# A change to a kernel

A Trainium2 kernel in Tile for eight cores. Each change is traced through the code before it is run; then its result is given, and at the end why.

## The inputs

From the reference program:

~~~python
kernel_name = 'mk_perceiver_d1_seqx_r4_7192e1'
~~~

The reference program's inputs, by name, type and shape, before any split over the cores:

~~~text
x: bfloat16 [8, 64, 256]
ctx_1024: bfloat16 [8, 1601, 256]
L0_xattn_Wq: bfloat16 [256, 256]
L0_xattn_bq: bfloat16 [256]
L0_xattn_Wk: bfloat16 [256, 256]
L0_xattn_bk: bfloat16 [256]
L0_xattn_Wv: bfloat16 [256, 256]
L0_xattn_bv: bfloat16 [256]
L0_xattn_Wo: bfloat16 [256, 256]
L0_xattn_bo: bfloat16 [256]
L0_attn_Wq: bfloat16 [256, 256]
L0_attn_bq: bfloat16 [256]
L0_attn_Wk: bfloat16 [256, 256]
L0_attn_bk: bfloat16 [256]
L0_attn_Wv: bfloat16 [256, 256]
L0_attn_bv: bfloat16 [256]
L0_ffn_centroids: bfloat16 [8, 256]
L0_ffn_routing_bias: bfloat16 [8]
L0_ffn_Wfc_r: bfloat16 [8, 1024, 256]
L0_ffn_Wproj_r: bfloat16 [8, 256, 1024]
L0_ffn_Wfc_sh: bfloat16 [2, 1024, 256]
L0_ffn_Wproj_sh: bfloat16 [2, 256, 1024]
~~~

## The kernel

This version passes the check below.

~~~python
import contextlib
import concourse.bass as bass
import concourse.tile as tile
from concourse import mybir
F32 = mybir.dt.float32
BF16 = mybir.dt.bfloat16
ACT = mybir.ActivationFunctionType
OP = mybir.AluOpType
AX = mybir.AxisListType
ALL = ("core_a", "core_b", "hbm")
GROUP = [list(range(8))]
def input_shard_spec():
    return {
        "x": (ALL, None, None),
        "ctx_1024": (ALL, None, None),
        "L0_ffn_Wfc_r": (ALL, None, None),
        "L0_ffn_Wproj_r": (ALL, None, None),
        "L0_ffn_Wfc_sh": ("core_a", ("core_b", "hbm"), None),
        "L0_ffn_Wproj_sh": ("core_a", None, ("core_b", "hbm")),
    }
def kernel(tc, ins, outs):
    nc = tc.nc
    with (
        tc.sbuf_pool(name="c", bufs=1) as cp,
        tc.sbuf_pool(name="w", bufs=2) as wp,
        tc.psum_pool(name="tp", bufs=4) as tpp,
        tc.psum_pool(name="st", bufs=1) as stp,
        tc.psum_pool(name="mm", bufs=2) as mmp,
    ):
        cnt = [0]
        def sb(shape, dt=BF16, name=None):
            cnt[0] += 1
            n = name or f"t{cnt[0]}"
            return cp.tile(shape, dt, name=n, tag=n)
        xall = [sb([128, 2, 8, 32], name=f"xall{k}") for k in range(2)]
        wcol = sb([128, 4, 1], F32, name="wcol")
        yin = [sb([128, 256], name=f"yin{t}") for t in range(4)]
        fin = {t: sb([16, 8, 256], name=f"fin{t}") for t in (2, 3)}
        fin2 = sb([32, 8, 256], name="fin01")
        order = {mybir.EngineType.PE, mybir.EngineType.Activation, mybir.EngineType.DVE, mybir.EngineType.Pool}
        with tc.manual_schedule(engines=order), contextlib.ExitStack() as later:
            body(tc, nc, ins, outs[0], later, sb, wp, tpp, stp, mmp, xall, wcol, yin, fin, fin2)
def body(tc, nc, ins, out, later, sb, wp, tpp, stp, mmp, xall, wcol, yin, fin, fin2):
    te, ve, se, gp, sy = nc.tensor, nc.vector, nc.scalar, nc.gpsimd, nc.sync
    vcopy = ve.tensor_copy
    scopy = se.copy
    cnt = [0]
    def pt(pool, tag, dt=F32):
        cnt[0] += 1
        return pool.tile([128, 512 if dt == F32 else 1024], dt, name=f"{tag}{cnt[0]}", tag=tag)
    def tpt():
        return pt(tpp, "tp", BF16)
    def mmt():
        return pt(mmp, "mm")
    ident = sb([128, 128], name="ident")
    ve.memset(ident[:], 1.0)
    causal = sb([128, 64], name="causal")
    ve.memset(causal[:], 0.0)
    warm = sb([128, 512], name="warm")
    ve.memset(warm[:, 0:256], 0.0)
    ve.memset(warm[:, 256:512], 0.0)
    bq1 = sb([64, 256], name="bq1")
    def ld(eng, t, key):
        eng.dma_start(out=t[:], in_=ins[key][:, :].rearrange("(k p) d -> p k d", p=128))
    def wt(name):
        return sb([128, 2, 256], name=name)
    ctx = ins["ctx_1024"][0]
    cn = sb([128, 13, 256], name="cn")
    def ldctx(eng, j):
        eng.dma_start(out=cn[:, 4 * j : 4 * j + 3, :],
                      in_=ctx[384 * j : 384 * j + 384, :].rearrange("(p n) d -> p n d", n=3))
    xs = sb([64, 256], name="xs")
    Wq1, WkT, WvT, Wo1, Wq2, Wk2, Wv2T = (wt(n) for n in ("Wq1", "WkT", "WvT", "Wo1", "Wq2", "Wk2", "Wv2T"))
    ld(se, Wq1, "L0_xattn_Wq")
    se.preload_act_table_set("natural_log_exp_and_others")
    cT = sb([128, 2, 13, 128], name="cT")
    sy.dma_start(out=xs[:], in_=ins["x"][0])
    sy.dma_start_transpose(out=WkT[:], in_=ins["L0_xattn_Wk"][:, :])
    ldctx(sy, 1)
    sy.dma_start_transpose(out=cT[:, :, 7:13, :].rearrange("p k c q -> p k (c q)"), in_=ctx[768:1536, :])
    ldctx(gp, 0)
    gp.dma_start(out=bq1[:], in_=ins["L0_xattn_bq"][:].partition_broadcast(64))
    gp.affine_select(out=ident[:], in_=ident[:], pattern=[[-1, 128]], compare_op=OP.is_equal,
                     fill=0.0, base=0, channel_multiplier=1)
    gp.affine_select(out=causal[:], in_=causal[:], pattern=[[-1, 64]], compare_op=OP.is_ge,
                     fill=-1e30, base=0, channel_multiplier=1)
    gp.dma_start(out=cn[0:65, 3, :], in_=ctx[1536:1601, :])
    bvb, xst, bos = sb([64, 256], name="bvb"), sb([128, 128], name="xst"), sb([128, 128], name="bos")
    bias, cent, rbr = sb([2, 256], name="bias"), sb([8, 256], name="cent"), sb([64, 8], name="rbr")
    xsb = sb([128, 128], F32, name="xsb")
    ld(gp, Wo1, "L0_xattn_Wo")
    gp.dma_start(out=bias[0:1, :], in_=ins["L0_xattn_bv"][:].unsqueeze(0))
    gp.dma_start(out=bias[1:2, :], in_=ins["L0_attn_bq"][:].unsqueeze(0))
    gp.dma_start(out=xst[:], in_=ins["x"][0].rearrange("q (h c) -> h q c", h=2))
    gp.dma_start(out=bos[:], in_=ins["L0_xattn_bo"][:].rearrange("(h c) -> h c", h=2).unsqueeze(1).to_broadcast([2, 64, 128]))
    gp.dma_start(out=cent[:], in_=ins["L0_ffn_centroids"][:, :])
    sy.dma_start_transpose(out=WvT[:], in_=ins["L0_xattn_Wv"][:, :])
    ld(sy, Wq2, "L0_attn_Wq")
    ld(sy, Wk2, "L0_attn_Wk")
    for lo in (768, 1152):
        sy.dma_start(out=cn[:, lo // 128 + 1 : lo // 128 + 4, :], in_=ctx[lo : lo + 384, :].rearrange("(n p) d -> p n d", p=128))
    Wf = sb([128, 10, 256], name="Wf")
    Wp = sb([128, 2, 1280], name="Wp")
    wfr = ins["L0_ffn_Wfc_r"][0].rearrange("(k p) d -> p k d", p=128)
    sy.dma_start(out=Wf[:, 0:4, :], in_=wfr[:, 0:4, :])
    gp.dma_start(out=Wf[:, 8:10, :], in_=ins["L0_ffn_Wfc_sh"][0].rearrange("(k p) d -> p k d", p=128))
    sy.dma_start_transpose(out=Wv2T[:], in_=ins["L0_attn_Wv"][:, :])
    sy.dma_start(out=rbr[:], in_=ins["L0_ffn_routing_bias"][:].partition_broadcast(64))
    ones = sb([128, 128], name="ones")
    ve.memset(ones[:], 1.0)
    onec = sb([128, 1], name="onec")
    ve.memset(onec[:], 1.0)
    eps1 = sb([128, 1], F32, name="eps1")
    ve.memset(eps1[:], 1e-5)
    oT, P2T, bS = sb([128, 2, 192], name="oT"), sb([64, 192], name="P2T"), sb([128, 2, 192], name="bS")
    for t in (oT, P2T, bS):
        ve.memset(t[:], 0.0)
    tgt = sb([64, 8], F32, name="tgt")
    ve.memset(tgt[:], 9.0)
    id64 = ident[0:64, 0:64]
    nm2 = sb([128, 1], name="nm2")
    ve.memset(nm2[:], 0.0)
    x2F = sb([128, 2, 64], F32, name="x2F")
    ra = sb([128, 1], name="ra")
    ve.memset(ra[:], 0.0)
    sel = sb([128, 4, 128], name="sel")
    def flat(t):
        return t.rearrange("p k t -> p (k t)")
    def tr(srcs, t=None):
        t = t or tpt()
        off = 0
        for s in srcs:
            p, f = s.shape
            te.transpose(t[0:f, off : off + p], s, ident[0:p, 0:p])
            off += p
        return t
    class LN:
        def __init__(self, src, n):
            self.src, self.n = src, n
            self.r = ra
            self.xc, self.xcT = sb([64, 256], name=n + "xc"), sb([128, 2, 64], name=n + "xcT")
        def rsqrt(self, v, add, scale):
            self.lv, self.std = sb([64, 1], F32, name=self.n + "lv"), sb([64, 1], F32, name=self.n + "std")
            se.activation(out=self.lv[:], in_=v, func=ACT.Ln, scale=scale, bias=add)
            se.activation(out=self.std[:], in_=self.lv[:], func=ACT.Exp, scale=0.5)
            se.activation(out=self.r[0:64, :], in_=self.lv[:], func=ACT.Exp, scale=-0.5)
        def center(self):
            ve.tensor_scalar(out=self.xc[:], in0=self.src, scalar1=self.mean, scalar2=None, op0=OP.subtract)
        def stats(self):
            st, mv = sb([64, 6], F32, name=self.n + "st"), sb([64, 2], F32, name=self.n + "mv")
            ve.bn_stats(out=st[:], in_=self.src)
            ve.bn_aggr(out=mv[:], in_=st[:])
            self.mean = mv[:, 0:1]
            self.rsqrt(mv[:, 1:2], eps1[0:64, :], 1.0)
            self.center()
        def transpose(self):
            self.t = tr([self.xc[:, k * 128 : k * 128 + 128] for k in range(2)])
        def evac(self):
            vcopy(out=flat(self.xcT[:]), in_=self.t[:, 0:128])
        def spread(self):
            self.p = mmt()
            te.matmul(self.p[:, 0:64], lhsT=self.r[:].to_broadcast([128, 128]), rhs=ident[:, 0:64], start=True, stop=True)
    def dup(t):
        return t.unsqueeze(1).to_broadcast([t.shape[0], 2, 64])
    def halves(out, left, right, rhs, start, stop):
        for h, w in enumerate((left, right)):
            te.matmul(out, lhsT=w, rhs=rhs[:, h, :], start=start and h == 0, stop=stop and h == 1,
                      skip_group_check=True)
    class LNS:
        def __init__(self, n):
            self.xc, self.xf = sb([128, 128], name=n + "xc"), sb([128, 129], F32, name=n + "xf")
            self.xcT, self.xT = sb([128, 2, 64], name=n + "xcT"), sb([128, 2, 64], name=n + "xT")
            self.sq, self.ss = sb([128, 128], name=n + "sq"), sb([128, 1], name=n + "ss")
            self.lv, self.rb = sb([128, 65], F32, name=n + "lv"), sb([128, 64], name=n + "rb")
            self.r = sb([128, 1], F32, name=n + "r")
        def rows(self, out, p, rz, base):
            n = out.shape[1]
            ve.scalar_tensor_tensor(out=out, in0=p[:, 0:n], scalar=rz, in1=base[:, 0:n], op0=OP.mult, op1=OP.add)
        def square(self):
            with nc.allow_low_precision("rounded as 1 / std is"):
                se.activation(out=self.sq[:], in_=self.xc[:], func=ACT.Square, accum_out=self.ss[:])
        def transpose(self):
            self.t = tr([self.xc[:]])
        def evac(self):
            vcopy(out=flat(self.xcT[:]), in_=self.t[:, 0:128])
        def spread(self, v, start=True, stop=True):
            if start:
                self.p = mmt()
            te.matmul(self.p[:, 0:64], lhsT=v[:].to_broadcast([128, 128]), rhs=pairs[:, 0:64], start=start, stop=stop,
                      skip_group_check=True)
        def columns(self, p, c, vs):
            self.c = p[:, c : c + 1]
            for n, v in enumerate(vs):
                te.matmul(self.c, lhsT=pairs[:], rhs=v[:], start=n == 0, stop=n == len(vs) - 1, skip_group_check=True)
        def rsqrt(self, bias):
            se.activation(out=self.lv[:, 0:64], in_=self.p[:, 0:64], func=ACT.Ln, scale=1.0 / 256, bias=bias)
            se.activation(out=self.rb[:], in_=self.lv[:, 0:64], func=ACT.Exp, scale=-0.5)
        def rsqrt_column(self, bias):
            se.activation(out=self.lv[:, 64:65], in_=self.c, func=ACT.Ln, scale=1.0 / 256, bias=bias)
            se.activation(out=self.r[:], in_=self.lv[:, 64:65], func=ACT.Exp, scale=-0.5)
        def scale(self):
            ve.tensor_tensor(out=self.xT[:], in0=self.xcT[:], in1=dup(self.rb[:]), op=OP.mult)
        def scale_part(self, k, part):
            ve.tensor_tensor(out=self.xT[:, k, part], in0=self.xcT[:, k, part], in1=self.rb[:, part], op=OP.mult)
    stB = pt(stp, "stB")
    stA = pt(stp, "stA")
    for _ in range(6):
        te.matmul(stB[:], lhsT=warm[:, 0:128], rhs=warm[:], start=True, stop=True)
    ve.memset(stA[64:128, 192:256], -1e30)
    nm = sb([128, 1], name="nm")
    ve.memset(nm[:], 0.0)
    def ctx_T(j, k):
        return tr([cn[:, 4 * j + a, k * 128 : k * 128 + 128] for a in range(3)])
    def ctx_evac(j, k, t, eng):
        eng(out=flat(cT[:, k, 4 * j : 4 * j + 3, :]), in_=t[:, 0:384])
    def scores(c):
        kp = 65 if c == 3 else 128
        s = stA[0:kp, c * 64 : c * 64 + 64] if c < 4 else stC[:, (c - 4) * 64 : (c - 4) * 64 + 64] if c < 7 else stB[:, (c - 7) * 64 : (c - 7) * 64 + 64]
        for k in range(2):
            te.matmul(s, lhsT=cT[:, k, c, 0:kp], rhs=AT[:, k, :], start=k == 0 and c in (0, 4, 7), stop=k == 1,
                      skip_group_check=True)
    Wvo, M2 = sb([128, 2, 2, 129], name="Wvo"), wt("M2")
    ln1 = LN(xs[:], "a")
    rbq = sb([128, 64], name="rbq")
    QT, AT = sb([128, 2, 64], name="QT"), sb([128, 2, 64], name="AT")
    ln1.stats()
    idf = sb([128, 128], F32, name="idf")
    vcopy(out=idf[:], in_=ident[:])
    pairs = sb([128, 128], name="pairs")
    for h in range(2):
        rows = slice(64 * h, 64 * h + 64)
        vcopy(out=pairs[rows].rearrange("p (a q) -> p a q", a=2),
                       in_=ident[rows, rows].unsqueeze(1).to_broadcast([64, 2, 64]))
    ln1.transpose()
    t0a = ctx_T(0, 0)
    stds = sb([64, 64], name="stds")
    ve.tensor_scalar(out=stds[:], in0=ident[0:64, 0:64], scalar1=ln1.std[:], scalar2=None, op0=OP.mult)
    ln1.evac()
    ctx_evac(0, 0, t0a, vcopy)
    ln1.spread()
    scopy(out=rbq[:], in_=ln1.p[:, 0:64])
    pq = mmt()
    for o in range(2):
        for i in range(2):
            te.matmul(pq[:, o * 64 : o * 64 + 64], lhsT=Wq1[:, i, o * 128 : o * 128 + 128], rhs=ln1.xcT[:, i, :],
                      start=i == 0 and o == 0, stop=False, skip_group_check=True)
    for o in range(2):
        te.matmul(pq[:, o * 64 : o * 64 + 64], lhsT=bq1[:, o * 128 : o * 128 + 128], rhs=stds[:],
                  start=False, stop=True, skip_group_check=True)
    ve.tensor_scalar(out=flat(QT[:]), in0=pq[:, 0:128], scalar1=1.0 / 16, scalar2=None, op0=OP.mult)
    t0b = ctx_T(0, 1)
    ctx_evac(0, 1, t0b, scopy)
    t4 = tpt()
    for k in range(2):
        te.transpose(t4[:, k * 128 : k * 128 + 65], cn[0:65, 3, k * 128 : k * 128 + 128], ident[0:65, 0:65])
    vcopy(out=cT[:, :, 3, 0:65], in_=t4[:, 0:256].rearrange("p (k c) -> p k c", k=2)[:, :, 0:65])
    pa = mmt()
    for i in range(2):
        for o in range(2):
            te.matmul(pa[:, i * 64 : i * 64 + 64], lhsT=WkT[:, o, i * 128 : i * 128 + 128], rhs=QT[:, o, :],
                      start=o == 0, stop=o == 1)
    t1b = ctx_T(1, 1)
    t1a = ctx_T(1, 0)
    ve.tensor_tensor(out=AT[:], in0=pa[:, 0:128].rearrange("p (k q) -> p k q", k=2), in1=dup(rbq[:]), op=OP.mult)
    ctx_evac(1, 0, t1a, vcopy)
    ctx_evac(1, 1, t1b, scopy)
    bT = sb([128, 2, 4], name="bT")
    stC = mmt()
    for c in range(13):
        scores(c)
    mx = sb([128, 2, 64], name="mx")
    mxb = sb([128, 64], name="mxb")
    ve.reduce_max(out=mx[:, 0, :], in_=stA[:, 0:256].rearrange("p (t q) -> p q t", q=64), axis=AX.X)
    ve.reduce_max(out=mxb[:], in_=stC[:, 0:192].rearrange("p (t q) -> p q t", q=64), axis=AX.X)
    ve.reduce_max(out=mx[:, 1, :], in_=stB[:, 0:384].rearrange("p (t q) -> p q t", q=64), axis=AX.X)
    ve.tensor_tensor(out=mx[:, 0, :], in0=mx[:, 0, :], in1=mxb[:], op=OP.max)
    gp.dma_start(out=Wf[:, 4:8, :], in_=wfr[:, 4:8, :])
    WfT = sb([128, 10, 2, 128], name="WfT")
    WpT = sb([128, 10, 256], name="WpT")
    def fill_f(g):
        t = tr([Wf[:, 2 * g + a, k * 128 : k * 128 + 128] for a in range(2) for k in range(2)])
        return lambda eng=scopy: eng(out=WfT[:, 2 * g : 2 * g + 2].rearrange("p j k f -> p (j k f)"), in_=t[:, 0:512])
    def fill_p(g, t=None):
        t = tr([Wp[:, k, (2 * g + a) * 128 : (2 * g + a) * 128 + 128] for a in range(2) for k in range(2)], t)
        return lambda eng=scopy: eng(out=WpT[:, 2 * g : 2 * g + 2].rearrange("p j d -> p (j d)"), in_=t[:, 0:512])
    def keep_warm(n, tag="stA"):
        d = pt(stp, tag)
        for _ in range(n):
            te.matmul(d[:, 0:256], lhsT=warm[:, 0:128], rhs=warm[:, 0:256], start=True, stop=True)
    tb = tpt()
    for k in range(2):
        te.transpose(tb[:, 4 * k : 4 * k + 2], bias[:, k * 128 : k * 128 + 128], ident[0:2, 0:2])
    junk = sb([128, 256], name="junk")
    def row_sum(out, src, acc):
        se.activation(out=out, in_=src, func=ACT.Copy, accum_out=acc)
    sw, nwm = sb([128, 2], F32, name="sw"), sb([128, 2], F32, name="nwm")
    wom = sb([128, 2], name="wom")
    row_sum(junk[:], Wo1[:, 0, :], sw[:, 0:1])
    scopy(out=bT[:, :, 0:2], in_=tb[:, 0:8].rearrange("p (k b) -> p k b", k=2)[:, :, 0:2])
    scopy(out=bS[:, :, 64:128], in_=bT[:, :, 0:1].to_broadcast([128, 2, 64]))
    row_sum(junk[:], Wo1[:, 1, :], sw[:, 1:2])
    se.mul(wom[:], sw[:], -1.0 / 256)
    cT8 = sb([128, 2, 8], F32, name="cT8")
    V2 = sb([64, 2, 129], name="V2")
    V2f, sv, mv2 = sb([64, 256], F32, name="V2f"), sb([64, 1], F32, name="sv"), sb([64, 1], F32, name="mv2")
    pv = [mmt(), None]
    def pv_fold(i):
        for o in range(2):
            te.matmul(pv[i][:, 0:256], lhsT=WvT[:, o, i * 128 : i * 128 + 128],
                      rhs=Wo1[:, o, :], start=o == 0, stop=o == 1)
    pM = [None, None]
    def fold(i):
        for o in range(2):
            te.matmul(pM[i][:, 0:256], lhsT=Wq2[:, o, i * 128 : i * 128 + 128],
                      rhs=Wk2[:, o, :], start=o == 0, stop=o == 1)
    px = pt(tpp, "tp")
    pv_fold(0)
    tm = tpt()
    for h in (1, 0):
        te.transpose(tm[0:64, 128 * h : 128 * h + 128], mx[:, h, :], ident[:])
    ve.reduce_max(out=nm[0:64, :], in_=tm[0:64, 0:256], axis=AX.X, negate=True)
    sxb, sxp = sb([128, 1], F32, name="sxb"), sb([128, 2], name="sxp")
    ve.scalar_tensor_tensor(out=xsb[:], in0=xst[:], scalar=1.0, in1=bos[:], op0=OP.mult, op1=OP.add, accum_out=sxb[:])
    swb = sb([128, 2], name="swb")
    gp.tensor_copy(out=swb[:], in_=sw[:])
    gp.tensor_copy(out=sxp[:, 0:1], in_=sxb[:])
    gp.tensor_tensor(out=sxp[:, 1:2], in0=sxb[:], in1=sxp[:, 0:1], op=OP.subtract)
    for o in range(2):
        halves(px[:, 0:128], bS[:, o, 64:192], bS[:, o, 0:128], Wo1[:, o, :].rearrange("p (h c) -> p h c", h=2), o == 0, o == 1)
    pv[1] = pt(tpp, "tp")
    pv_fold(1)
    for i in range(2):
        for o in range(2):
            te.matmul(pv[0][:, 256 + i : 257 + i], lhsT=WvT[:, o, i * 128 : i * 128 + 128], rhs=wom[:, o : o + 1],
                      start=o == 0, stop=o == 1)
    scopy(out=nwm[:], in_=pv[0][:, 256:258])
    def center(i):
        se.activation(out=Wvo[:, i, :, 0:128], in_=pv[i][:, 0:256].rearrange("p (h c) -> p h c", h=2), func=ACT.Identity,
                      bias=nwm[:, i : i + 1])
    gp.tensor_scalar(out=Wvo[:, :, :, 128], in0=nwm[:].unsqueeze(2).to_broadcast([128, 2, 2]), scalar1=-1.0, scalar2=None,
                     op0=OP.mult)
    gp.dma_start(out=bvb[:], in_=ins["L0_attn_bv"][:].partition_broadcast(64))
    PT = sb([128, 15, 64], name="PT")
    def at(c):
        return c if c < 7 else c + 1
    xbc = sb([128, 129], F32, name="xbc")
    for s, lo, hi in ((stA, 0, 3), (stA, 3, 4), (stC, 4, 7), (stB, 7, 13)):
        base, n = (64 * 3, 65) if lo == 3 else (0, 128)
        te.matmul(s[0:n, base : base + (hi - lo) * 64], lhsT=nm[:].to_broadcast([128, n]),
                  rhs=ident[:, 0:64].unsqueeze(1).to_broadcast([128, hi - lo, 64]),
                  start=False, stop=True, skip_group_check=True)
    for i in range(2):
        te.matmul(px[:, 128:129], lhsT=pairs[:], rhs=sxp[:, i : i + 1], start=i == 0, stop=False, skip_group_check=True)
    for o in range(2):
        te.matmul(px[:, 128:129], lhsT=bT[:, o, 0:1].to_broadcast([128, 128]), rhs=swb[:, o : o + 1], start=False,
                  stop=o == 1, skip_group_check=True)
    pM[0] = pt(tpp, "tp")
    fold(0)
    ve.tensor_scalar(out=Wvo[:, 1, :, 0:128], in0=pv[1][:, 0:256].rearrange("p (h c) -> p h c", h=2), scalar1=nwm[:, 1:2],
                     scalar2=None, op0=OP.add)
    parts = ((0, 4), (4, 7), (7, 10), (10, 13))
    for lo, hi in parts:
        s, base = (stA, 0) if lo < 4 else (stC, 4) if lo < 7 else (stB, 7)
        se.activation(out=PT[:, at(lo) : at(lo) + hi - lo, :].rearrange("p t q -> p (t q)"), in_=s[:, (lo - base) * 64 : (hi - base) * 64],
                      func=ACT.Exp)
    center(0)
    po = [mmt(), pt(tpp, "tp")]
    def pv_mm(k, c):
        kp = 65 if c == 3 else 128
        te.matmul(po[k][:, 0:64], lhsT=cn[0:kp, c, k * 128 : k * 128 + 128], rhs=PT[0:kp, at(c), :], start=c == 0, stop=c == 12)
    with nc.allow_low_precision("summed again over the partitions in fp32"):
        ve.reduce_sum(out=PT[:, 7, :], in_=PT[:, 0:7, :].rearrange("p t q -> p q t"), axis=AX.X)
    ve.tensor_scalar(out=xbc[:, 128:129], in0=px[:, 128:129], scalar1=1.0 / 256, scalar2=None, op0=OP.mult)
    ve.scalar_tensor_tensor(out=xbc[:, 0:128], in0=px[:, 0:128], scalar=xbc[:, 128:129], in1=xsb[:], op0=OP.subtract, op1=OP.add)
    gp.tensor_copy(out=PT[:, 14, :], in_=PT[:, 7, :])
    gp.dma_start(out=Wp[:, :, 0:1024], in_=ins["L0_ffn_Wproj_r"][0].rearrange("(k p) f -> p k f", p=128))
    gp.dma_start(out=Wp[:, :, 1024:1280], in_=ins["L0_ffn_Wproj_sh"][0].rearrange("(k p) f -> p k f", p=128))
    for lo, hi in parts:
        for k in range(2):
            for c in range(lo, hi):
                pv_mm(k, c)
    for k in range(2):
        scopy(out=oT[:, k, 64:128], in_=po[k][:, 0:64])
    se.mul(M2[:, 0, :], pM[0][:, 0:256], 1.0 / 16)
    pz = pt(stp, "stB")
    for i in range(7):
        te.matmul(pz[:, 0:1], lhsT=PT[:, 7 + i : 9 + i, :].rearrange("p t q -> p (t q)"), rhs=onec[:], start=i == 0, stop=i == 6)
    rz = sb([128, 1], F32, name="rz")
    ve.reciprocal(out=rz[:], in_=pz[:, 0:1])
    px1 = mmt()
    for k in range(2):
        halves(px1[:, 0:129], oT[:, k, 64:192], oT[:, k, 0:128], Wvo[:, k], k == 0, k == 1)
    pM[1] = pt(tpp, "tp")
    fold(1)
    cc = later.enter_context(
        tc.collective(replica_groups=GROUP, shared_outs=[t[:] for t in [*xall, wcol, *yin, *fin.values(), fin2]], sems=10))
    ln2 = LNS("b")
    ln2.rows(ln2.xc[:], px1, rz[:], xbc)
    ln2.square()
    se.mul(M2[:, 1, :], pM[1][:, 0:256], 1.0 / 16)
    ln2.rows(ln2.xf[:], px1, rz[:], xbc)
    pu = pt(stp, "stA")
    for k in range(2):
        for o in range(2):
            te.matmul(pu[:, k : k + 1], lhsT=Wk2[:, o, k * 128 : k * 128 + 128], rhs=bT[:, o, 1:2],
                      start=o == 0, stop=o == 1)
    u2 = sb([128, 2], name="u2")
    f0 = fill_f(0)
    ln2.transpose()
    f1 = fill_f(1)
    ln2.evac()
    ve.tensor_scalar(out=u2[:], in0=pu[:, 0:2], scalar1=1.0 / 16, scalar2=None, op0=OP.mult)
    ln2.spread(ln2.ss)
    ln2.columns(ln2.p, 64, [ln2.ss])
    se.activation(out=ln2.lv[:], in_=ln2.p[:, 0:65], func=ACT.Ln, scale=1.0 / 256, bias=eps1[:])
    se.activation(out=ln2.rb[:], in_=ln2.lv[:, 0:64], func=ACT.Exp, scale=-0.5)
    se.activation(out=ln2.r[:], in_=ln2.lv[:, 64:65], func=ACT.Exp, scale=-0.5)
    pU = mmt()
    for k in range(2):
        for i in range(2):
            te.matmul(pU[:, k * 64 : k * 64 + 64], lhsT=M2[:, i, k * 128 : k * 128 + 128],
                      rhs=ln2.xcT[:, i, :], start=i == 0, stop=i == 1)
    f0()
    pV = pt(stp, "stA")
    for i in range(2):
        te.matmul(pV[0:64, 0:256], lhsT=ln2.xcT[:, i, :], rhs=Wv2T[:, i, :], start=i == 0, stop=i == 1)
    A2T = sb([128, 2, 64], name="A2T")
    ln2.scale()
    ve.tensor_tensor(out=A2T[:], in0=pU[:, 0:128].rearrange("p (k q) -> p k q", k=2), in1=dup(ln2.rb[:]), op=OP.mult)
    ve.scalar_tensor_tensor(out=V2f[:], in0=pV[0:64, 0:256], scalar=ln2.r[0:64, :], in1=bvb[:], op0=OP.mult, op1=OP.add,
                            accum_out=sv[:])
    f1()
    tb = tpt()
    for k in range(2):
        te.transpose(tb[:, 8 * k : 8 + 8 * k], cent[:, k * 128 : k * 128 + 128], ident[0:8, 0:8])
    scopy(out=flat(cT8[:]), in_=tb[:, 0:16])
    ps2, pst = mmt(), pt(stp, "stB")
    te.matmul(ps2[0:64, 0:64], lhsT=ident[:, 0:64], rhs=causal[:], start=True, stop=False)
    te.matmul(pst[0:64, 0:64], lhsT=causal[:], rhs=ident[:, 0:64], start=True, stop=False)
    for k in range(2):
        te.matmul(ps2[0:64, 0:64], lhsT=u2[:, k : k + 1].to_broadcast([128, 64]), rhs=ln2.xT[:, k, :], start=False, stop=False)
    for k in range(2):
        te.matmul(ps2[0:64, 0:64], lhsT=A2T[:, k, :], rhs=ln2.xT[:, k, :], start=False, stop=k == 1)
    for k in range(2):
        te.matmul(pst[0:64, 0:64], lhsT=ln2.xT[:, k, :], rhs=u2[:, k : k + 1].to_broadcast([128, 64]), start=False, stop=False)
    for k in range(2):
        te.matmul(pst[0:64, 0:64], lhsT=ln2.xT[:, k, :], rhs=A2T[:, k, :], start=False, stop=False)
    ve.reduce_max(out=nm2[0:64, :], in_=ps2[0:64, 0:64], axis=AX.X, negate=True)
    ve.tensor_scalar(out=mv2[:], in0=sv[:], scalar1=1.0 / 256, scalar2=None, op0=OP.mult)
    vcopy(out=V2[:, :, 128], in_=mv2[:].to_broadcast([64, 2]))
    ve.tensor_scalar(out=V2[:, :, 0:128], in0=V2f[:].rearrange("p (h c) -> p h c", h=2), scalar1=mv2[:], scalar2=None,
                     op0=OP.subtract)
    te.matmul(pst[0:64, 0:64], lhsT=nm2[:].to_broadcast([128, 64]), rhs=ident[:, 0:64], start=False, stop=True)
    f2 = fill_f(2)
    rz2 = sb([128, 1], F32, name="rz2")
    se.activation(out=P2T[:, 64:128], in_=pst[0:64, 0:64], func=ACT.Exp)
    f2()
    pr2 = mmt()
    for h in range(2):
        te.matmul(pr2[:, 0:1], lhsT=P2T[:, 64 - 64 * h : 192 - 64 * h], rhs=onec[0:64, :],
                  start=h == 0, stop=h == 1)
    zs, ez = sb([128, 1], F32, name="zs"), sb([128, 1], name="ez")
    vcopy(out=zs[:], in_=pr2[:, 0:1])
    ve.reciprocal(out=rz2[:], in_=pr2[:, 0:1])
    se.activation(out=ez[:], in_=zs[:], func=ACT.Square, scale=(128 * 1e-5) ** 0.5)
    pZ = mmt()
    halves(pZ[:, 0:129], P2T[:, 64:192], P2T[:, 0:128], V2, True, True)
    f3 = fill_f(3)
    f4 = fill_f(4)
    ln3 = LNS("c")
    ve.scalar_tensor_tensor(out=ln3.xc[:], in0=ln2.xf[:, 0:128], scalar=pr2[:, 0:1], in1=pZ[:, 0:128], op0=OP.mult, op1=OP.add)
    ln3.rows(ln3.xf[:], pZ, rz2[:], ln2.xf)
    ln3.square()
    rawb = sb([64, 8], F32, name="rawb")
    ln3.transpose()
    ln3.evac()
    f3(vcopy)
    f4(vcopy)
    ln3.spread(ez, stop=False)
    p1 = fill_p(1, pt(stp, "stA", BF16))
    ln3.spread(ln3.ss, start=False)
    px3 = pt(stp, "stB")
    ln3.columns(px3, 128, [ez, ln3.ss])
    te.matmul(px3[:, 0:128], lhsT=ln3.xf[:, 0:128], rhs=idf[:], start=True, stop=True)
    ln3.rsqrt(0.0)
    ln3.rsqrt_column(0.0)
    r3, r3h, r31 = sb([128, 1], F32, name="r3"), sb([64, 1], F32, name="r3h"), sb([128, 1], F32, name="r31")
    dum = sb([1, 1], F32, name="dum")
    se.activation(out=dum[:], in_=ln3.r[0:1, :], func=ACT.Gelu)
    p0 = fill_p(0, mmp.tile([128, 1024], BF16, name="p0", tag="mm"))
    for k in range(2):
        for h in range(2):
            half = slice(32 * h, 32 * h + 32)
            ln3.scale_part(k, half)
            sem = cc.sems[(0, 6, 7, 7)[2 * k + h]]
            inc = cc.remote_dma_broadcast_einops(xall[k][:, h], ln3.xT[:, k, half], remote_sem=sem,
                                                 repeat="R p c -> S p R c")
            if k == 0:
                cc.wait_inc(sem, inc, acquire=[xall[k][:, h]])
    cc.wait_inc(cc.sems[7], 2 * inc, acquire=[xall[1][:]])
    vcopy(out=flat(x2F[:]), in_=px3[:, 0:128])
    p4 = fill_p(4)
    p4(vcopy)
    p2 = fill_p(2)
    p2(vcopy)
    p0(vcopy)
    p3 = fill_p(3)
    pr = pt(stp, "stB")
    for k in range(2):
        te.matmul(pr[0:64, 0:8], lhsT=x2F[:, k, :], rhs=cT8[:, k, :], start=k == 0, stop=k == 1)
    gp.tensor_tensor(out=r3[:], in0=ln3.r[:], in1=zs[:], op=OP.mult)
    gp.tensor_scalar(out=r3h[:], in0=r3[0:64, :], scalar1=0.5, scalar2=None, op0=OP.mult)
    gp.tensor_scalar(out=r31[:], in0=r3[:], scalar1=1.0, scalar2=None, op0=OP.add)
    p1()
    ve.scalar_tensor_tensor(out=rawb[:], in0=pr[0:64, 0:8], scalar=r3[0:64, :], in1=rbr[:], op0=OP.mult, op1=OP.add)
    p3(vcopy)
    gp.memset(sel[:].rearrange("p t a -> p (t a)"), 0.0)
    th1, th2, th3 = (sb([64, 8], F32, name=f"th{i}") for i in range(3))
    m8, rep, mask, mth, hw, comb = (sb([64, 8], F32, name=n) for n in ("m8", "rep", "mask", "mth", "hw", "comb"))
    st1, nt = sb([64, 1], F32, name="st1"), sb([64, 1], F32, name="nt")
    xr = sb([64, 256], F32, name="xr")
    xhl = [sb([128, 256], name=f"xhl{i}") for i in range(2)]
    for t in xhl:
        gp.memset(t[64:128, :], 0.0)
    hT = sb([128, 10, 4, 8, 16], name="hT")
    psh = [pt(stp, "stA"), pt(stp, "stB")]
    order = [8, 9, 0, 1, 2, 3, 4, 5, 6, 7]
    ph = {}
    def hrow(j, t4):
        return hT[:, j, t4].rearrange("p r q -> p (r q)")
    def shared(t4, n):
        te.matmul(psh[t4 // 2][:, t4 % 2 * 256 : t4 % 2 * 256 + 256], lhsT=hrow(8 + n, t4), rhs=WpT[:, 8 + n, :],
                  start=n == 0, stop=n == 1)
    def ffn1(n, k, half=None):
        if k == 0 and not half:
            ph[n] = tpp.tile([128, 512], F32, name=f"ph{n}", tag="tp")
        for h in range(2) if half is None else (half,):
            te.matmul(ph[n][:, 256 * h : 256 * h + 256], lhsT=WfT[:, order[n], k, :], rhs=xall[k][:, h],
                      start=k == 0 and h == 0, stop=k == 1, skip_group_check=True)
    def gelu(n):
        se.activation(out=hT[:, order[n]].rearrange("p (h t) r q -> p h r t q", h=2),
                      in_=ph[n][:].rearrange("p (h r t q) -> p h r t q", h=2, r=8, t=2), func=ACT.Gelu)
    for half in range(2):
        for n in range(3):
            ffn1(n, 0, half)
    for n in range(3):
        ffn1(n, 1)
        gelu(n)
        if n == 0:
            xrs = sb([128, 128], F32, name="xrs")
            ve.tensor_scalar(out=xrs[:], in0=ln3.xf[:, 0:128], scalar1=r31[:], scalar2=ln3.xf[:, 128:129], op0=OP.mult, op1=OP.add)
            for h in range(2):
                gp.dma_start(out=xr[:, 128 * h : 128 * h + 128], in_=xrs[64 * h : 64 * h + 64, :])
        if n == 1:
            se.activation(out=th2[:], in_=rawb[:], func=ACT.Tanh, scale=0.5)
            se.activation(out=th1[:], in_=pr[0:64, 0:8], func=ACT.Tanh, scale=r3h[:])
            ve.max(out=m8[:], in_=th2[:])
            vcopy(out=tgt[:, 0:2], in_=m8[:, 0:2])
            ve.match_replace(out=rep[:], in_to_replace=tgt[:], in_values=th2[:], imm_value=-5.0)
            ve.tensor_tensor(out=mask[:], in0=rep[:], in1=th2[:], op=OP.not_equal)
            ve.tensor_tensor(out=mth[:], in0=mask[:], in1=th1[:], op=OP.mult)
            ve.reduce_sum(out=st1[:], in_=mth[:], axis=AX.X)
            ve.tensor_scalar(out=nt[:], in0=st1[:], scalar1=-0.25, scalar2=None, op0=OP.mult)
    for n in range(3, 10):
        ffn1(n, 0)
        ffn1(n, 1)
        if n == 6:
            se.activation(out=th3[:], in_=th1[:], func=ACT.Tanh, scale=0.5, bias=nt[:])
            ve.tensor_scalar(out=hw[:], in0=th3[:], scalar1=0.5, scalar2=0.5, op0=OP.mult, op1=OP.add)
            ve.tensor_tensor(out=comb[:], in0=hw[:], in1=mask[:], op=OP.mult)
            inc = cc.remote_dma_broadcast_einops(wcol[:], comb[:].unsqueeze(2), remote_sem=cc.sems[1],
                                                 rearrange="R (t p) S o -> S (R p) t o", sizes={"t": 4})
            cc.wait_inc(cc.sems[1], inc, acquire=[wcol[:]])
            ve.tensor_copy(out=xhl[0][0:64, :], in_=xr[:])
            ve.tensor_tensor(out=xhl[1][0:64, :], in0=xr[:], in1=xhl[0][0:64, :], op=OP.subtract)
            with nc.allow_low_precision("sums of zeros and a one"):
                for t in range(4):
                    ve.reduce_sum(out=sel[:, t, 16 * t : 16 * t + 16], in_=ident[:].rearrange("p (r q) -> p q r", q=16), axis=AX.X)
        gelu(n)
        if n >= 4:
            shared((n - 4) // 2, n % 2)
    for n in range(2):
        shared(3, n)
    ysh = sb([128, 4, 256], F32, name="ysh")
    for h in range(2):
        vcopy(out=ysh[:, 2 * h : 2 * h + 2, :].rearrange("p t c -> p (t c)"), in_=psh[h][:])
    ysb = [sb([128, 256], name=f"ysb{t}") for t in range(4)]
    fo = [sb([64, 256], name=f"fo{t}") for t in range(4)]
    pf = {}
    def routed(t4):
        for lo, hi in ((0, 256),) if t4 < 3 else ((0, 128), (128, 192), (192, 256)):
            py = tpp.tile([128, 512], F32, name=f"py{t4}_{lo}", tag="tp")
            for j in range(8):
                te.matmul(py[:, 0 : hi - lo], lhsT=hrow(j, t4), rhs=WpT[:, j, lo:hi], start=j == 0, stop=j == 7)
            ve.scalar_tensor_tensor(out=ysb[t4][:, lo:hi], in0=py[:, 0 : hi - lo], scalar=wcol[:, t4, :],
                                    in1=ysh[:, t4, lo:hi], op0=OP.mult, op1=OP.add)
        sem = cc.sems[(2, 2, 3, 4)[t4]]
        inc = cc.remote_dma_broadcast_einops(yin[t4][:], ysb[t4][:], remote_sem=sem, rearrange="R (S p) c -> S (R p) c")
        if t4 == 1:
            cc.wait_inc(sem, 2 * inc, acquire=[yin[0][:], yin[1][:]])
        elif t4 > 1:
            cc.wait_inc(sem, inc, acquire=[yin[t4][:]])
    def reduce_mm(t4):
        pf[t4] = mmt()
        te.matmul(pf[t4][:, 0:256], lhsT=sel[:, t4, :], rhs=yin[t4][:], start=True, stop=True)
    def finish(t4):
        lo = 16 * t4
        ve.tensor_tensor(out=fo[t4][:], in0=pf[t4][0:64, 0:256], in1=xr[:], op=OP.add)
        sem, dst = cc.sems[5 if t4 < 2 else 8], fin2[lo : lo + 16] if t4 < 2 else fin[t4][:]
        inc = cc.remote_dma_broadcast_einops(dst, fo[t4][lo : lo + 16, :], remote_sem=sem, repeat="R p c -> S p R c")
        if t4 == 1:
            cc.wait_inc(sem, 2 * inc, acquire=[fin2[:]])
            sy.dma_start(out=out[:, 0:32, :].rearrange("r p c -> p r c"), in_=fin2[:])
        elif t4 == 2:
            cc.wait_inc(sem, inc, acquire=[fin[t4][:]])
            sy.dma_start(out=out[:, lo : lo + 16, :].rearrange("r p c -> p r c"), in_=fin[t4][:])
    for t in range(4):
        routed(t)
    for t in range(3):
        reduce_mm(t)
        finish(t)
    pl = [pt(stp, "stB"), pt(stp, "stA")]
    for h in range(2):
        for i in range(2):
            te.matmul(pl[h][0:64, 0:128], lhsT=ident[:, 0:64], rhs=xhl[i][:, h * 128 : h * 128 + 128], start=i == 0, stop=False)
    for h in range(2):
        te.matmul(pl[h][0:64, 0:128], lhsT=sel[:, 3, 0:64], rhs=yin[3][:, h * 128 : h * 128 + 128], start=False, stop=True)
    vcopy(out=fo[3][:, 0:128], in_=pl[0][0:64, 0:128])
    scopy(out=fo[3][:, 128:256], in_=pl[1][0:64, 0:128])
    inc = cc.remote_dma_broadcast_einops(fin[3][:], fo[3][48:64, :], remote_sem=cc.sems[9], repeat="R p c -> S p R c")
    cc.wait_inc(cc.sems[9], inc, acquire=[fin[3][:]])
    sy.dma_start(out=out[:, 48:64, :].rearrange("r p c -> p r c"), in_=fin[3][:])
~~~

## The check

Each version is built for the chip and then run in the instruction-level simulator with its race detector on. The run must end, and the outputs must be finite and agree with the reference within bounds. A version can fail by a data race, a semaphore race, a deadlock, NaN or inf, wrong values, a read of memory that it has not written, or a refusal by the build. The simulator fills memory that was never written with NaN and refuses most reads of bytes that still belong to an earlier tile. Tile gives a tile its slot at its first write; tiles of one tag take their slots in the order in which the code first writes them, while other ready work may be reordered; a deadlock over slots is found when the kernel is built.

## Change 1, to the kernel above

~~~diff
--- before.py
+++ after.py
@@ -349,13 +349,6 @@
         te.matmul(s[0:n, base : base + (hi - lo) * 64], lhsT=nm[:].to_broadcast([128, n]),
                   rhs=ident[:, 0:64].unsqueeze(1).to_broadcast([128, hi - lo, 64]),
                   start=False, stop=True, skip_group_check=True)
-    for i in range(2):
-        te.matmul(px[:, 128:129], lhsT=pairs[:], rhs=sxp[:, i : i + 1], start=i == 0, stop=False, skip_group_check=True)
-    for o in range(2):
-        te.matmul(px[:, 128:129], lhsT=bT[:, o, 0:1].to_broadcast([128, 128]), rhs=swb[:, o : o + 1], start=False,
-                  stop=o == 1, skip_group_check=True)
-    pM[0] = pt(tpp, "tp")
-    fold(0)
     ve.tensor_scalar(out=Wvo[:, 1, :, 0:128], in0=pv[1][:, 0:256].rearrange("p (h c) -> p h c", h=2), scalar1=nwm[:, 1:2],
                      scalar2=None, op0=OP.add)
     parts = ((0, 4), (4, 7), (7, 10), (10, 13))
@@ -370,8 +363,6 @@
         te.matmul(po[k][:, 0:64], lhsT=cn[0:kp, c, k * 128 : k * 128 + 128], rhs=PT[0:kp, at(c), :], start=c == 0, stop=c == 12)
     with nc.allow_low_precision("summed again over the partitions in fp32"):
         ve.reduce_sum(out=PT[:, 7, :], in_=PT[:, 0:7, :].rearrange("p t q -> p q t"), axis=AX.X)
-    ve.tensor_scalar(out=xbc[:, 128:129], in0=px[:, 128:129], scalar1=1.0 / 256, scalar2=None, op0=OP.mult)
-    ve.scalar_tensor_tensor(out=xbc[:, 0:128], in0=px[:, 0:128], scalar=xbc[:, 128:129], in1=xsb[:], op0=OP.subtract, op1=OP.add)
     gp.tensor_copy(out=PT[:, 14, :], in_=PT[:, 7, :])
     gp.dma_start(out=Wp[:, :, 0:1024], in_=ins["L0_ffn_Wproj_r"][0].rearrange("(k p) f -> p k f", p=128))
     gp.dma_start(out=Wp[:, :, 1024:1280], in_=ins["L0_ffn_Wproj_sh"][0].rearrange("(k p) f -> p k f", p=128))
@@ -379,9 +370,16 @@
         for k in range(2):
             for c in range(lo, hi):
                 pv_mm(k, c)
+        if hi == 7:
+            for i in range(2):
+                te.matmul(px[:, 128:129], lhsT=pairs[:], rhs=sxp[:, i : i + 1], start=i == 0, stop=False, skip_group_check=True)
+            for o in range(2):
+                te.matmul(px[:, 128:129], lhsT=bT[:, o, 0:1].to_broadcast([128, 128]), rhs=swb[:, o : o + 1], start=False,
+                          stop=o == 1, skip_group_check=True)
+    ve.tensor_scalar(out=xbc[:, 128:129], in0=px[:, 128:129], scalar1=1.0 / 256, scalar2=None, op0=OP.mult)
+    ve.scalar_tensor_tensor(out=xbc[:, 0:128], in0=px[:, 0:128], scalar=xbc[:, 128:129], in1=xsb[:], op0=OP.subtract, op1=OP.add)
     for k in range(2):
         scopy(out=oT[:, k, 64:128], in_=po[k][:, 0:64])
-    se.mul(M2[:, 0, :], pM[0][:, 0:256], 1.0 / 16)
     pz = pt(stp, "stB")
     for i in range(7):
         te.matmul(pz[:, 0:1], lhsT=PT[:, 7 + i : 9 + i, :].rearrange("p t q -> p (t q)"), rhs=onec[:], start=i == 0, stop=i == 6)
@@ -390,6 +388,8 @@
     px1 = mmt()
     for k in range(2):
         halves(px1[:, 0:129], oT[:, k, 64:192], oT[:, k, 0:128], Wvo[:, k], k == 0, k == 1)
+    pM[0] = pt(tpp, "tp")
+    fold(0)
     pM[1] = pt(tpp, "tp")
     fold(1)
     cc = later.enter_context(
@@ -397,8 +397,8 @@
     ln2 = LNS("b")
     ln2.rows(ln2.xc[:], px1, rz[:], xbc)
     ln2.square()
+    ve.tensor_scalar(out=M2[:, 0, :], in0=pM[0][:, 0:256], scalar1=1.0 / 16, scalar2=None, op0=OP.mult)
     se.mul(M2[:, 1, :], pM[1][:, 0:256], 1.0 / 16)
-    ln2.rows(ln2.xf[:], px1, rz[:], xbc)
     pu = pt(stp, "stA")
     for k in range(2):
         for o in range(2):
@@ -410,6 +410,7 @@
     f1 = fill_f(1)
     ln2.evac()
     ve.tensor_scalar(out=u2[:], in0=pu[:, 0:2], scalar1=1.0 / 16, scalar2=None, op0=OP.mult)
+    ln2.rows(ln2.xf[:], px1, rz[:], xbc)
     ln2.spread(ln2.ss)
     ln2.columns(ln2.p, 64, [ln2.ss])
     se.activation(out=ln2.lv[:], in_=ln2.p[:, 0:65], func=ACT.Ln, scale=1.0 / 256, bias=eps1[:])
~~~

### Trace

1. The diff, in order.
 - Hunk 1 removes the four `px[:, 128:129]` matmuls and `pM[0] = pt(tpp, "tp")` with `fold(0)` from before the exponentials.
 - Hunk 2 removes the two DVE lines that fill `xbc` from before the Pool copy of `PT[:, 14, :]`.
 - Hunk 3 puts the four matmuls inside the `parts` loop under `if hi == 7`, puts the `xbc` lines after the loop, and drops the ScalarE `se.mul(M2[:, 0, :], ...)`.
 - Hunk 4 puts `pM[0]` and `fold(0)` after the `px1` matmuls.
 - Hunk 5 writes `M2[:, 0, :]` by `ve.tensor_scalar` after `ln2.square()` and takes away the `ln2.rows(ln2.xf...)` line.
 - Hunk 6 puts that line back after `u2`.
 - Tags touched are "tp" (4 slots) and "mm" (2 slots). No semaphore number or shape changes.

2. The `px` column. Do the matmuls still run exactly once? `parts` is (0,4), (4,7), (7,10), (10,13), so `hi` is 4, 7, 10, 13 and the branch is taken on the second trip only. The first has `start=True` at `i == 0`, then three accumulate and the last has `stop=True` at `o == 1`. The Trainium skill's PSUM page says that a first matmul clears the written-bits of the whole bank and leaves the data. Columns 0:128 of `px` were completed by `halves(...)` earlier on the same PE queue, and nothing accumulates onto them later. Their data stand.

3. Does interleaving with the `pv_mm` groups disturb an open sum? At that point `po[0]` and `po[1]` have c = 0..6 added and are open until c = 12. They are separate PSUM tiles, each padded to a bank, and `px` is a third. The clear in the bank of `px` reaches neither.

4. Operands of those matmuls. `sxp` columns 0 and 1 are written by Pool from `sxb`, which `ve.scalar_tensor_tensor(out=xsb[:] ...)` accumulates; `swb` is copied from `sw`; `bT[:, :, 0:2]` comes from `scopy`. All stand earlier in the code than the new place and none waits for the `parts` loop. This closes.

5. `xbc`. Outside the two `xbc` lines it is read first by `ln2.rows(ln2.xc[:], px1, rz[:], xbc)`. Columns 128 and 0:128 are now written after the loop but before that line, on the same DVE queue, with dependencies tracked by tile. On DVE the order is `Wvo[:, 1]`, `reduce_sum` into `PT[:, 7]`, the two `xbc` lines, then `reciprocal` of `pz`. The `xbc` lines wait for PE up to the second trip, and PE up to there waits for the exponentials on ScalarE and for the release of bank slots. Does ScalarE wait for DVE's `xbc`? The exponentials need the `nm` matmuls, `center(0)` needs `pv[0]` and `nwm`; neither needs `xbc`. No cycle.

6. Tag "tp", first writes in new order: `tb`, `tm`, `px`, `pv[1]`, `po[1]`, `pM[0]`, `pM[1]`, `f0`, the `ln2` transpose, `f1`, the second `tb`.
 - `po[1]`: four before it are `tb`, `tm`, `px`, `pv[1]`. `tb` is read last by `scopy(out=bT...)` and `tm` by `reduce_max(out=nm...)`, both earlier, so two slots are free.
 - `pM[0]`: it takes the other of those two. Live are then at most `px`, `pv[1]`, `po[1]`, `pM[0]`.
 - `pM[1]`: needs one of `pv[1]` (released by the DVE write of `Wvo[:, 1]`), `px` (released by `xbc`), or `po[1]` (released by the `oT` copies). All these precede it in code.
 - `f0` and the `ln2` transpose take the other two.
 - `f1`: held are `pM[0]`, `pM[1]`, `f0` and the transpose. Who releases first without needing `f1`?

7. The last question, run by hand. `pM[0]` is read by the new DVE line, directly behind `ln2.rows(ln2.xc...)`. That one needs `px1`, `rz` and `xbc`, all produced by PE work before `fold(0)`. `pM[1]` is read by `se.mul` behind `ln2.square()`, which needs `xc` only. Neither waits for `f1` or for `f0()`, so `f1` gets a slot. The second `tb` follows once the other `pM`, the transpose (by `evac`) or `f0` (by `f0()`) is released; all of these readers precede it in code and wait on earlier PE work.

8. Tag "mm": `stC`, `pv[0]`, `po[0]`, `px1`, `ln2.p`, `pU`. `po[0]` follows the exponential of part (4,7), which frees `stC`; `px1` follows `center(0)`, the last reader of `pv[0]`; `ln2.p` follows `scopy(out=oT[:, 0...])`, which frees `po[0]`. `pU` needs `px1` released or `ln2.p` released. `px1` is now held longer, until `rows(ln2.xf...)`.

9. Can the longer hold close a loop? DVE reaches `rows(ln2.xf...)` after `evac` and `u2`. `evac` needs the transpose, `u2` needs `pu`; both are on PE before `spread`, and so before `pU`. Also `spread` and `columns` write `ln2.p`, in the slot of `po[0]`, and do not wait for `px1` to be released. The loop does not close.

10. Readers of `xf`: the first is `ve.scalar_tensor_tensor(out=ln3.xc[:], in0=ln2.xf[:, 0:128] ...)`, far behind. `rows` takes `n = 129`, and `px1[:, 0:129]` and `xbc[:, 0:129]` are fully written. `ln2.evac` reads only `self.t`, so its move ahead of `xf` is harmless.

11. The new operand `ve.tensor_scalar(out=M2[:, 0, :], in0=pM[0][:, 0:256], scalar1=1.0 / 16, ...)`. One fp32 PSUM input, a bf16 SBUF output, 256 elements each. VectorE may read PSUM and takes one PSUM tensor here. The reader is `pU`, with `M2[:, 0, ...]` at `i == 0`, later in code on PE; ScalarE writes the other half, `M2[:, 1, :]`, from another bank. The scale is the same, 1/16.

12. `fold(0)` sources: `Wq2` and `Wk2` are loaded once and never overwritten, so the later read sees the same bytes. "stA" and "stB" keep their orders: `pu` is released by `u2` before `pV`, and `pz` follows the exponentials as it did. The collective context and all its waits are untouched, and so is every DMA.

13. Weighing. Every moved write precedes its reader, both tag rotations drain, and sums and scales are unaltered. The riskiest new access is the first write of `f1` with four "tp" tiles held; the DVE read of `pM[0]` placed right behind `ln2.rows(ln2.xc...)` closes it. For `pU`, the `xf` line stands before `spread`. The forecast is a pass.

Verdict before the run: it passes the check (chance of passing: 95 in 100).

### Result

The version passed the check.

## Why change 1 passed

A near version read memory that it had not written, or went out of bounds:

~~~text
concourse.bass_interp.WorkerFailure: Worker process crashed during simulation: 1 (exit code 1), 2 (exit code 1), 3 (exit code 1), 4 (exit code 1), 6 (exit code 1), 7 (exit code 1), 8 (exit code 1)
Worker 1 raised RuntimeError: Attempt to read data for psum tensor tp15_332 (id: 15) accessed memory that's potentially conflicting with
- tp10_266 (line 50, id: 10)
(The other workers' errors are in this exception's `raised`, and on stderr.)
~~~

From that version to this one (the hunks that bear on the fault; 4 others are left out):

~~~diff
--- before.py
+++ after.py
@@ -365,6 +364,4 @@
     with nc.allow_low_precision("summed again over the partitions in fp32"):
         ve.reduce_sum(out=PT[:, 7, :], in_=PT[:, 0:7, :].rearrange("p t q -> p q t"), axis=AX.X)
-    ve.tensor_scalar(out=xbc[:, 128:129], in0=px[:, 128:129], scalar1=1.0 / 256, scalar2=None, op0=OP.mult)
-    ve.scalar_tensor_tensor(out=xbc[:, 0:128], in0=px[:, 0:128], scalar=xbc[:, 128:129], in1=xsb[:], op0=OP.subtract, op1=OP.add)
     gp.tensor_copy(out=PT[:, 14, :], in_=PT[:, 7, :])
     gp.dma_start(out=Wp[:, :, 0:1024], in_=ins["L0_ffn_Wproj_r"][0].rearrange("(k p) f -> p k f", p=128))
@@ -380,4 +377,6 @@
                 te.matmul(px[:, 128:129], lhsT=bT[:, o, 0:1].to_broadcast([128, 128]), rhs=swb[:, o : o + 1], start=False,
                           stop=o == 1, skip_group_check=True)
+    ve.tensor_scalar(out=xbc[:, 128:129], in0=px[:, 128:129], scalar1=1.0 / 256, scalar2=None, op0=OP.mult)
+    ve.scalar_tensor_tensor(out=xbc[:, 0:128], in0=px[:, 0:128], scalar=xbc[:, 128:129], in1=xsb[:], op0=OP.subtract, op1=OP.add)
     for k in range(2):
         scopy(out=oT[:, k, 64:128], in_=po[k][:, 0:64])
~~~

The easiest place to break was the `px` column. Columns 0:128 of `px` come from `halves(...)`. Column 128 comes only from the four matmuls now under `if hi == 7`. The reader `ve.tensor_scalar(out=xbc[:, 128:129], in0=px[:, 128:129], ...)` stands after the `parts` loop, so it depends on them, and it stays ahead of the first `rows(..., xbc)`.

The near version kept both `xbc` lines before the loop. Tile takes dependencies in code order, so that read did not wait for matmuls written later. Counting `pt` calls makes `px` `tp15` and `t1b` `tp10`. First writes on "tp" run `t1b`, `t1a`, `tb`, `tm`, `px`; here, in four slots, `px` follows `t1b`. `t1b` filled 384 bf16 columns, 768 bytes; fp32 column 128 is bytes 512 to 515, unwritten by `px` and still owned by `t1b`. The message names exactly this pair, read as `tp15_332` against `tp10_266`. The message names tensors only, but `px` has just two readers, both `xbc` lines, and the second reads only columns 0:128, which `halves(...)` had written; the column read is the one that touches stale bytes.

The rule, a read must follow in code the write it needs, comes from the code and the stated check; the message confirms it. The chip was not run.

The trace in hindsight. The forecast was right. Step 5 decided it: the `xbc` lines come after the loop, "wait for PE up to the second trip", and precede `ln2.rows(ln2.xc...)`. Step 2 adds that the branch runs once and leaves columns 0:128 intact.

The recounted tag orders and slot releases in steps 6 to 9 hold. Step 13 ranked the `f1` slot as the riskiest access, while the near run failed at the `px` column read; the steps had covered that order without naming the stale bytes. The pass settles the doubts over "tp" and "mm" slots.

To carry over. When matmuls that fill one column of a PSUM tile are moved down into a loop, check that every reader of that column also stands after them in the code. Compare the column's bytes with what the slot's previous tile wrote.
